# A change to a kernel

A Trainium2 kernel in raw Bass for eight cores. Each change is traced through the code before it is run; then its result is given, and at the end why.

## The inputs

From the reference program:

~~~python
kernel_name = 'mk_seq_postln_d1_jaxref_1024_51e3da'
def setup_inputs(seed: int = 0):
    np.random.seed(seed)
    _w = jnp.asarray
    def _L0_attn_setup():
        import jax, jax.numpy as jnp
        import numpy as np
        from jax import lax
        BATCH, LENGTH, D_MODEL = (2, 2048, 1024)
        D_STATE, D_CONV, D_INNER = (16, 4, 2048)
        key = jax.random.key(seed)
        ks = jax.random.split(key, 9)
        s = 0.02
        return {'x': jax.random.normal(ks[0], (BATCH, LENGTH, D_MODEL), jnp.float32), 'W_in': jax.random.normal(ks[1], (D_MODEL, 2 * D_INNER), jnp.float32) * s, 'conv_w': jax.random.normal(ks[2], (D_INNER, 1, D_CONV), jnp.float32) * s, 'conv_b': jax.random.normal(ks[3], (D_INNER,), jnp.float32) * s, 'W_xproj': jax.random.normal(ks[4], (D_INNER, 2 * D_STATE), jnp.float32) * s, 'W_dt': jax.random.normal(ks[5], (D_INNER, D_INNER), jnp.float32) * s, 'b_dt': jax.random.normal(ks[6], (D_INNER,), jnp.float32) * s, 'A_log': jnp.log(jnp.arange(1, D_STATE + 1, dtype=jnp.float32)), 'D_param': jnp.ones((D_INNER,), jnp.float32), 'W_out': jax.random.normal(ks[7], (D_INNER, D_MODEL), jnp.float32) * s}
    _L0_attn_in = _L0_attn_setup()
    def _L0_ffn_setup():
        import jax, jax.numpy as jnp
        import numpy as np
        TOP_K = 2
        key = jax.random.key(seed)
        ks = jax.random.split(key, 8)
        B, S, D = (2, 2048, 1024)
        N_r, N_s = (16, 2)
        u = jax.random.normal(ks[0], (B, S, D), dtype=jnp.float32)
        centroids = jax.random.normal(ks[1], (N_r, D), dtype=jnp.float32)
        expert_biases = jnp.zeros((N_r,), dtype=jnp.float32)
        Wr = jax.random.normal(ks[2], (N_r, D, D), dtype=jnp.float32) * (1.0 / np.sqrt(D))
        br = jax.random.normal(ks[3], (N_r, D), dtype=jnp.float32) * 0.01
        Ws = jax.random.normal(ks[4], (N_s, D, D), dtype=jnp.float32) * (1.0 / np.sqrt(D))
        bs = jax.random.normal(ks[5], (N_s, D), dtype=jnp.float32) * 0.01
        return {'u': u, 'centroids': centroids, 'expert_biases': expert_biases, 'Wr': Wr, 'br': br, 'Ws': Ws, 'bs': bs}
    _L0_ffn_in = _L0_ffn_setup()
    _d = {
        "L0_attn_x": _L0_attn_in["x"],
        "L0_attn_W_in": _L0_attn_in["W_in"],
        "L0_attn_conv_w": _L0_attn_in["conv_w"],
        "L0_attn_conv_b": _L0_attn_in["conv_b"],
        "L0_attn_W_xproj": _L0_attn_in["W_xproj"],
        "L0_attn_W_dt": _L0_attn_in["W_dt"],
        "L0_attn_b_dt": _L0_attn_in["b_dt"],
        "L0_attn_A_log": _L0_attn_in["A_log"],
        "L0_attn_D_param": _L0_attn_in["D_param"],
        "L0_attn_W_out": _L0_attn_in["W_out"],
        "L0_ffn_centroids": _L0_ffn_in["centroids"],
        "L0_ffn_expert_biases": _L0_ffn_in["expert_biases"],
        "L0_ffn_Wr": _L0_ffn_in["Wr"],
        "L0_ffn_br": _L0_ffn_in["br"],
        "L0_ffn_Ws": _L0_ffn_in["Ws"],
        "L0_ffn_bs": _L0_ffn_in["bs"],
    }
    _x0 = _d["L0_attn_x"]
    _d["L0_attn_x"] = jax.random.normal(jax.random.fold_in(jax.random.key(seed), 1), (4, 4096, 1024), dtype=_x0.dtype)
    del _x0
    return _d
~~~

## The kernel

This version passes the check below. Parts that the changes do not touch are left out, as marked.

~~~python
import contextlib
import numpy as np
import concourse.bass as bass
import concourse.mybir as mybir
from concourse.bass_utils import run_bass_kernel_spmd
F32 = mybir.dt.float32
BF16 = mybir.dt.bfloat16
I32 = mybir.dt.int32
ALU = mybir.AluOpType
AF = mybir.ActivationFunctionType
AX = mybir.AxisListType
D = 1024
C2 = 2048
NST = 16
TV = 4096
TA = 256
NCH = TV // TA
UW = 2 * TA
NU = 128
CT = C2 // 128
DT = D // 128
NEXP = 16
EPS = 1e-5
SPLIT = 11
NTX = 2 * SPLIT
NJX = 2 * NTX * 128 // 256
NBX = (2 * NTX * 128 + 16 * 255) // 256
NX = 3
NCV = 2
NDT = 2
RD = 10
RU = 12
RB = 4
RY = 6
RS = 3
RG = 3
LAG = 3
POOL_N = (2, 5, 8, 11, 14)
def tasks_at(nk, pk, k, u):
    out = []
    t = k + 1
    if t < nk:
        if u < 64 and u % 8 == 1:
            out.append(("xi", t, u // 8, 2))
        if u < 64 and u % 8 == 5:
            out.append(("cv", t, u // 8, 2))
        if u == 66:
            out.append(("bc", t, 0, 2))
        if k >= 0 and u >= 72 and (u - 72) % 7 == 0:
            out.append(("dt", t, (u - 72) // 7, 1))
    if k == 0 and u % 16 == 8 and u < 112:
        out.append(("dt", 0, u // 16 + 1, 2))
    if t < nk:
        if k >= 0 and u >= 69 and (u - 69) % 7 == 0 and u < 125:
            out.append(("dt", t, (u - 69) // 7, 0))
        if k < 0 and u == 69:
            out.append(("dt", t, 0, 2))
        if t >= pk and u == 124:
            out.append(("rs", t, 0, 2))
    if k >= pk and u in (10, 26, 42, 58, 74, 89, 109):
        out.append(("rs", k, (10, 26, 42, 58, 74, 89, 109).index(u) + 1, 2))
    return out
# ... lines 63 to 81 left out
        self.r0 = pk * NU
        self.cd, self.cp = [], []
        d = q = 0
        for i in range(self.n):
            self.cd.append(d)
            self.cp.append(q)
            if i >= self.r0:
                if i % NST in POOL_N:
                    q += 1
                else:
                    d += 1
        self.nd, self.np = d, q
def build_nc():
    nc = bass.Bass("TRN2", target_bir_lowering=False)
    es = contextlib.ExitStack()
    nc._es = es
    dm = lambda n, s, t, k="ExternalInput": nc.dram_tensor(n, s, t, kind=k).ap()
    role_t = dm("role", [1, 1], I32)
    x_f = dm("x_f", [NCH, 128, DT * TA], F32)
    W_inx = dm("W_inx", [16, 128, 2 * 8 * 128], F32)
    convd = dm("convd", [8, 128, 2 * 4 * 128], F32)
    W_dtx = dm("W_dtx", [8, 128, 2 * CT * 128], F32)
# ... lines 104 to 114 left out
    tcon_f = dm("tcon_f", [128, 32 + NJX + NBX + 1], F32)
    tokid_i = dm("tokid_i", [128, NTX], I32)
    spk = "Internal"
    x_bf = dm("x_bf", [NCH, 128, DT * TA], BF16, spk)
    Wi_bf = dm("Wi_bf", [16, 128, 2048], BF16, spk)
    cv_bf = dm("cv_bf", [8, 128, 1024], BF16, spk)
    Wd_bf = dm("Wd_bf", [8, 128, 4096], BF16, spk)
    Wo_bf = dm("Wo_bf", [128, CT * D], BF16, spk)
    g_sp = dm("g_sp", [SPLIT, 128, CT * TA], BF16, spk)
    bc_hbm = dm("bc_hbm", [NCH, 32, TA], F32, spk)
    Wr_bf = dm("Wr_bf", [NEXP * 128, DT * D], BF16, spk)
    ids_hbm_x = dm("ids_hbm", [NEXP * NTX * 64, 2], I32, spk)
    x1_hbm = dm("x1_hbm", [NTX * 128, D], BF16, spk)
    y_hbm = dm("y_hbm", [NBX * 256, D], F32, spk)
    o = dm("o", [NTX * 128, D], F32, "ExternalOutput")
    PP = es.enter_context(nc.psum_tensor("PP", [128, 4096], F32))
    pb = [PP[:, i * 512:(i + 1) * 512] for i in range(8)]
    S = lambda n: es.enter_context(nc.semaphore(n))
    s_const = S("s_const")
# ... lines 134 to 151 left out
    s_bcw = S("s_bcw")
    s_gst = [S(f"s_gst{i}") for i in range(RG)]
    s_mm = S("s_mm")
    s_ev = S("s_ev")
    s_halo = S("s_halo")
    s_u = S("s_u")
    s_xib = S("s_xib")
    s_e = S("s_e")
    s_d = S("s_d")
    s_sr = S("s_sr")
    s_dA = S("s_dA")
    s_keep = S("s_keep")
    s_dbu = S("s_dbu")
    s_scan = S("s_scan")
    s_du = S("s_du")
    s_ymd = S("s_ymd")
    s_ymp = S("s_ymp")
    s_ya = S("s_ya")
    s_gate = S("s_gate")
    t_lc = S("t_lc")
    t_cc = S("t_cc")
    t_ce = S("t_ce")
# ... lines 174 to 217 left out
    def program(R, pl):
        esF = contextlib.ExitStack()
        NK, PK = pl.nk, pl.pk
        NN, R0 = pl.n, pl.r0
        USE, SLOT, STEP = pl.use, pl.slot, pl.step
        NPAIR = 8 * (NK - PK)
        NTT = 2 * (NK - PK)
        TCAP = NTT * 128
        NBLK = (2 * TCAP + 16 * 255) // 256
        NJ = 2 * TCAP // 256
        ids_hbm = ids_hbm_x[0:NEXP * TCAP // 2]
        sid128 = es.enter_context(nc.sbuf_tensor(f"sid128{R}", [128, 128], F32))
        sf = lambda n, s, t: esF.enter_context(nc.sbuf_tensor(n + R, s, t))
        colt = sf("colt", [128, 3 * CT + NST], F32)
        negA = sf("negA", [128, NST], F32)
# ... lines 233 to 240 left out
        u_b = [sf(f"u{i}", [128, UW], F32) for i in range(RU)]
        d_b = [sf(f"d{i}", [128, UW], F32) for i in range(RD)]
        du = [sf(f"du{i}", [128, UW], F32) for i in range(2)]
        dBu = [sf(f"dBu{i}", [128, UW], F32) for i in range(RB)]
        ym = [sf(f"ym{i}", [128, UW], F32) for i in range(RY)]
        hS = [sf(f"hS{i}", [128, UW], F32) for i in range(2)]
        sres = [sf(f"sres{i}", [128, UW], F32) for i in range(RS)]
        g_b = [sf(f"g{i}", [128, UW], BF16) for i in range(RG)]
        bcl = [sf(f"bcl{i}", [128, UW], F32) for i in range(NST)]
        bcst = [sf(f"bcst{i}", [32, TA], F32) for i in range(2)]
        carry = sf("carry", [128, 2 * NU], F32)
        cvb_c = colt[:, 0:CT]
        bdt_c = colt[:, CT:2 * CT]
        Dp_c = colt[:, 2 * CT:3 * CT]
        Alog = colt[:, 3 * CT:3 * CT + NST]
        xr3 = xiraw[:].rearrange("p (c n) -> p c n", n=TA + 3)
        half = lambda ap: ap.rearrange("p (c t) -> p c t", t=TA)
        decay = pb[0:2]
        hP = pb[2:5]
        yP = pb[5]
        dense = pb[6:8]
        def h_at(i):
            if i >= R0 and i % NST in POOL_N:
                return hS[pl.cp[i] % 2][:]
            return hP[i % 3]
        def ym_wait(e, i):
            if i % NST in POOL_N:
                e.wait_ge(s_ymp, pl.cp[i] + 1)
            else:
                e.wait_ge(s_ymd, pl.cd[i] + 1)
        def pool_front(ge):
            cast = lambda dst, src, sem: ge.dma_start(out=dst, in_=src).then_inc(sem, 16)
            flat = lambda ap: ap.rearrange("a p c -> (a p) c")
            wide = lambda ap: ap.rearrange("a p (h c) -> (a p h) c", c=2048)
# ... lines 275 to 288 left out
            for k in range(3, NK):
                cast(x_bf[k], x_f[k], c_xr)
            def make_dbu(i):
                q, n = i // NST, i % NST
                if n == 0:
                    ge.wait_ge(s_du, q + 1)
                ge.wait_ge(s_bc[n], 16 * (i // NU + 1))
                if i >= RB:
                    ge.wait_ge(s_scan, i - RB + 1)
                ge.tensor_tensor(half(dBu[i % RB][:]), half(du[q % 2][:]),
                                 bcl[n][:, 0:TA].rearrange("p (o t) -> p o t", o=1).broadcast_to([128, 2, TA]),
                                 ALU.mult).then_inc(s_dbu, 1)
            def make_ym(i):
                ge.wait_ge(s_scan, i + 1)
                if i - R0 >= RY:
                    ge.wait_ge(s_ya, i - R0 - RY + 1)
                ge.tensor_tensor(half(ym[i % RY][:]), half(h_at(i)),
                                 bcl[i % NST][:, TA:].rearrange("p (o t) -> p o t", o=1).broadcast_to([128, 2, TA]),
                                 ALU.mult).then_inc(s_ymp, 1)
            make_dbu(0)
            make_dbu(1)
# ... lines 310 to 326 left out
        def sp_front(sy):
# ... lines 328 to 343 left out
            def load_wx(j):
                kind, k, p = pl.seq["x"][j]
                if j >= NX:
                    sy.wait_ge(s_mm, USE[pl.seq["x"][j - NX]] + 1)
                if kind == "xi" and k == 0:
                    sy.wait_ge(c_wi[p // 2], 16)
                if kind == "rs" and k == PK:
                    sy.wait_ge(c_rs, 64)
                sy.dma_start(out=wx[j % NX][:],
                             in_=Wi_bf[p + (8 if kind == "rs" else 0)]).then_inc(s_wx[j % NX], 16)
            def load_wcv(j):
                kind, k, p = pl.seq["cv"][j]
                if j >= NCV:
                    sy.wait_ge(s_mm, USE[pl.seq["cv"][j - NCV]] + 1)
                if k == 0:
                    sy.wait_ge(c_cv[p // 4], 16)
                sy.dma_start(out=wcv[j % NCV][:], in_=cv_bf[p]).then_inc(s_wcv[j % NCV], 16)
            def load_wdt(j):
                kind, k, p = pl.seq["dt"][j]
                if j >= NDT:
                    sy.wait_ge(s_mm, USE[pl.seq["dt"][j - NDT]] + 1)
                if k == 0:
                    sy.wait_ge(c_dt[p // 2], 16)
                sy.dma_start(out=wdt[j % NDT][:], in_=Wd_bf[p]).then_inc(s_wdt[j % NDT], 16)
            def store_bc(k):
                sy.wait_ge(s_ev, USE[("bc", k, 0)] + 1)
                sy.dma_start(out=bc_hbm[k], in_=bcst[k % 2][:]).then_inc(s_bcw, 16)
            def load_bc(k, n):
                sy.wait_ge(s_bcw, 16 * (k + 1))
                i = (k - 1) * NU + 7 * NST + n
                if k >= 1:
                    sy.wait_ge(s_dbu, i + 1)
                    if i >= R0:
                        ym_wait(sy, i)
                if k >= PK:
                    sy.dma_start(out=bcl[n][:].rearrange("p (j t) -> p j t", t=TA),
                                 in_=bc_hbm[k].rearrange("(j n) t -> n j t", n=NST)[n:n + 1]
                                 .broadcast_to([128, 2, TA])).then_inc(s_bc[n], 16)
                else:
                    sy.dma_start(out=bcl[n][:, 0:TA],
                                 in_=bc_hbm[k][n:n + 1, :].broadcast_to([128, TA])).then_inc(s_bc[n], 16)
            def store_g(r):
                k, p = PK + r // 8, r % 8
                sy.wait_ge(s_gate, r + 1)
                sy.dma_start(out=g_sp[k - PK][:, p * UW:(p + 1) * UW], in_=g_b[r % RG][:]).then_inc(s_gst[r % RG], 16)
            act[0].append((load_x, 0))
            for j in range(len(pl.seq["x"])):
                act[0 if j < NX else STEP[pl.seq["x"][j - NX]] + 1].append((load_wx, j))
            for j in range(len(pl.seq["cv"])):
                act[0 if j < NCV else STEP[pl.seq["cv"][j - NCV]] + 1].append((load_wcv, j))
            for j in range(len(pl.seq["dt"])):
                act[50 if j < NDT else STEP[pl.seq["dt"][j - NDT]] + 1].append((load_wdt, j))
            act[64].append((load_x, 1))
            for k in range(NK):
                act[k * NU + 71].append((store_bc, k))
                if k + 2 < NK:
                    act[(k + 1) * NU + 112].append((load_x, k + 2))
                for n in range(NST):
                    act[k * NU + (76 if k == 0 else 116 + n)].append((load_bc, k, n))
            for r in range(NPAIR):
                act[NU + R0 + NST * (r + 1) + 8].append((store_g, r))
            for todo in act:
                for f, *a in todo:
                    f(*a)
        def pe_front(te):
# ... lines 409 to 454 left out
            def sum_y(i):
                q, n = i // NST, i % NST
                r = (i - R0) // NST
                ym_wait(te, i)
                if n == 0 and r >= 1:
                    te.wait_ge(s_gate, r)
# ... lines 461 to 478 left out
        def act_front(se):
            se.wait_ge(s_const, 32)
            se.activation(out=negA[:], in_=Alog, func=AF.Exp).then_inc(s_expA, 1)
            se.wait_ge(s_negA, 1)
            se.wait_ge(s_init, 2)
            def evac(key):
# ... lines 485 to 489 left out
                if kind == "xi":
# ... lines 491 to 493 left out
                    se.activation(out=xr3[:, 2 * p:2 * p + 2, 3:3 + TA], in_=half(b),
                                  func=AF.Copy).then_inc(s_ev, 1)
                if kind == "cv":
                    if q >= RU:
                        se.wait_ge(s_du, q - RU + 1)
                        i = NST * (q - RU)
                        if i >= R0:
                            se.wait_ge(s_ya, i - R0 + 1)
                        se.wait_ge(s_xib, q - RU + 1)
                    for c in range(2):
                        ct = 2 * p + c
                        ins = se.activation(out=u_b[q % RU][:, c * TA:(c + 1) * TA],
                                            in_=b[:, c * TA:(c + 1) * TA],
                                            func=AF.Identity, bias=cvb_c[:, ct:ct + 1])
                    ins.then_inc(s_ev, 1)
                if kind == "bc":
                    if k >= 2:
                        se.wait_ge(s_bcw, 16 * (k - 1))
                    se.activation(out=bcst[k % 2][:], in_=b[0:32, 0:TA], func=AF.Copy).then_inc(s_ev, 1)
                    if k + 1 < NK:
                        se.wait_ge(s_mm, USE[("cv", k, 7)] + 1)
                        se.activation(out=xr3[:, :, 0:3], in_=xr3[:, :, TA:TA + 3],
                                      func=AF.Copy).then_inc(s_halo, 1)
                if kind == "dt":
                    if q >= RD:
                        se.wait_ge(s_du, q - RD + 1)
                        se.wait_ge(s_dA, NST * (q - RD + 1))
                    for c in range(2):
                        ct = 2 * p + c
                        ins = se.activation(out=d_b[q % RD][:, c * TA:(c + 1) * TA],
                                            in_=b[:, c * TA:(c + 1) * TA],
                                            func=AF.Exp, bias=bdt_c[:, ct:ct + 1])
                    ins.then_inc(s_ev, 1)
                    se.wait_ge(s_ev, t + 1)
                    se.activation(out=d_b[q % RD][:], in_=d_b[q % RD][:], func=AF.Ln,
                                  bias=1.0).then_inc(s_d, 1)
                if kind == "rs":
                    r = 8 * (k - PK) + p
                    if r >= RS:
                        se.wait_ge(s_gate, r - RS + 1)
                    se.activation(out=sres[r % RS][:], in_=b, func=AF.Copy).then_inc(s_ev, 1)
            def silu_u(q):
                se.wait_ge(s_ev, USE[("cv", q // 8, q % 8)] + 1)
                se.activation(out=u_b[q % RU][:], in_=u_b[q % RU][:], func=AF.Silu).then_inc(s_u, 1)
            def cast_u(q):
                k, p = q // 8, q % 8
                if k >= 2:
                    se.wait_ge(s_mm, USE[("dt", k - 2, 7)] + 1)
                se.wait_ge(s_u, q + 1)
                se.activation(out=xib[k % 2][:, p * UW:(p + 1) * UW], in_=u_b[q % RU][:],
                              func=AF.Copy).then_inc(s_xib, 1)
            def silu_res(r):
                se.wait_ge(s_ev, USE[("rs", PK + r // 8, r % 8)] + 1)
                se.activation(out=sres[r % RS][:], in_=sres[r % RS][:], func=AF.Silu).then_inc(s_sr, 1)
            def make_decay(i):
                q, n = i // NST, i % NST
                if n == 0:
                    se.wait_ge(s_d, SLOT[("dt", q // 8, q % 8)] + 1)
                if i >= 2:
                    se.wait_ge(s_scan, i - 1)
                se.activation(out=decay[i % 2], in_=d_b[q % RD][:], func=AF.Exp,
                              scale=negA[:, n:n + 1]).then_inc(s_dA, 1)
            def keep_carry(i):
                se.wait_ge(s_scan, i + 1)
                c = 2 * (i % NU)
                se.activation(out=carry[:, c:c + 2].rearrange("p (c o) -> p c o", o=1),
                              in_=half(h_at(i))[:, :, TA - 1:TA], func=AF.Copy).then_inc(s_keep, 1)
            for g in range((NK + 1) * NU):
                k, u = g // NU - 1, g % NU
                i = g - NU
                if i == 0:
                    make_decay(0)
                if i >= 0 and i + 1 < NN:
                    make_decay(i + 1)
                if i >= 1:
                    keep_carry(i - 1)
                if g >= LAG:
                    for kind, tk, p, part in pl.at[g - LAG]:
                        if part != 0:
                            evac((kind, tk, p))
                if k + 1 < NK and u < 65 and u % 16 == 0 and u > 0:
                    q = 8 * (k + 1) + 2 * (u // 16 - 1)
                    silu_u(q)
                    silu_u(q + 1)
                if k >= PK and u % 16 == 0 and u > 0:
                    silu_res(8 * (k - PK) + u // 16)
                if k + 1 < NK and u < 65 and u % 16 == 0 and u > 0:
                    cast_u(q)
                    cast_u(q + 1)
                if k + 1 >= PK and k + 1 < NK and u == 127:
                    silu_res(8 * (k + 1 - PK))
            keep_carry(NN - 1)
        def dve_front(ve):
            ve.memset(xr3[:, :, 0:3], 0.0).then_inc(s_halo, 1)
            ve.memset(carry[:], 0.0).then_inc(s_init, 1)
            ve.wait_ge(s_expA, 1)
            ve.tensor_scalar_mul(negA[:], negA[:], -1.0).then_inc(s_negA, 1)
            for ct in range(CT):
                dg = ve.tensor_scalar(diagD[:, ct * 128:(ct + 1) * 128], sid128[:], Dp_c[:, ct:ct + 1], None, ALU.mult)
            dg.then_inc(s_init, 1)
            ve.wait_ge(s_init, 2)
            def make_du(q):
                ve.wait_ge(s_u, q + 1)
                ve.wait_ge(s_d, SLOT[("dt", q // 8, q % 8)] + 1)
                if q >= 2:
                    ve.wait_ge(s_dbu, NST * (q - 1))
                ve.tensor_tensor(du[q % 2][:], d_b[q % RD][:], u_b[q % RU][:], ALU.mult).then_inc(s_du, 1)
            def scan(i):
                ve.wait_ge(s_dbu, i + 1)
                ve.wait_ge(s_dA, i + 1)
                if i >= 3:
                    ve.wait_ge(s_keep, i - 2)
                if i >= R0:
                    if i % NST in POOL_N:
                        if pl.cp[i] >= 2:
                            ve.wait_ge(s_ymp, pl.cp[i] - 1)
                    elif i >= R0 + 3 and pl.cd[i - 2] > 0:
                        ve.wait_ge(s_ymd, pl.cd[i - 2])
                c0 = 2 * (i % NU)
                h = h_at(i)
                for c in range(2):
                    sc = ve.tensor_tensor_scan(out=h[:, c * TA:(c + 1) * TA],
                                               data0=decay[i % 2][:, c * TA:(c + 1) * TA],
                                               data1=dBu[i % RB][:, c * TA:(c + 1) * TA],
                                               initial=carry[:, c0 + c:c0 + c + 1],
                                               op0=ALU.mult, op1=ALU.add)
                sc.then_inc(s_scan, 1)
            def make_ym(i):
                ve.wait_ge(s_scan, i + 1)
                ve.wait_ge(s_keep, i + 1)
                ve.wait_ge(s_bc[i % NST], 16 * (i // NU + 1))
                if i - R0 >= RY:
                    ve.wait_ge(s_ya, i - R0 - RY + 1)
                ve.tensor_tensor(half(ym[i % RY][:]), half(h_at(i)),
                                 bcl[i % NST][:, TA:].rearrange("p (o t) -> p o t", o=1).broadcast_to([128, 2, TA]),
                                 ALU.mult).then_inc(s_ymd, 1)
            def gate(r):
                ve.wait_ge(s_ya, NST * (r + 1))
                ve.wait_ge(s_sr, r + 1)
                if r >= RG:
                    ve.wait_ge(s_gst[r % RG], 16 * (r // RG))
                ve.tensor_tensor(g_b[r % RG][:], yP, sres[r % RS][:], ALU.mult).then_inc(s_gate, 1)
            make_du(0)
            for i in range(NN):
                q, n = i // NST, i % NST
                scan(i)
                j = i - 2
                if j >= R0 and j % NST not in POOL_N:
                    make_ym(j)
                if n == 12 and i + 4 < NN:
                    make_du(q + 1)
                if n == 6 and i - NST >= R0:
                    gate((i - R0) // NST - 1)
            for j in range(NN - 2, NN):
                if j % NST not in POOL_N:
                    make_ym(j)
            gate(NPAIR - 1)
        def front_done(e):
            e.wait_ge(s_gate, NPAIR)
            for i in range(RG):
                e.wait_ge(s_gst[i], 16 * ((NPAIR - i + RG - 1) // RG))
            e.wait_ge(s_keep, NN)
            e.wait_ge(s_ya, NN - R0)
            e.wait_ge(s_mm, len(USE))
            e.wait_ge(s_ev, len(USE))
# ... lines 659 to 662 left out
        NSUB = 2 * NBLK
        def alloc_tail():
            st = lambda n, s, t: tl.setdefault(n, esT.enter_context(nc.sbuf_tensor(n + R, s, t)))
# ... lines 666 to 705 left out
            sp = lambda n, s, t: tl.setdefault(n, esP.enter_context(nc.sbuf_tensor(n + R, s, t)))
# ... lines 707 to 720 left out
        def alloc_blocks():
            sq = lambda n, s, t: tl.setdefault(n, esB.enter_context(nc.sbuf_tensor(n + R, s, t)))
            for i in range(3):
                sq(f"we{i}", [128, DT * D], BF16)
                sq(f"xg{i}", [128, 2 * D], BF16)
                sq(f"bT{i}", [128, D], BF16)
                sq(f"ys{i}", [128, 2 * D], F32)
            for i in range(4):
                sq(f"idt{i}", [128, 2], I32)
        def sp_tail1(sy):
            sy.dma_start(out=tl["tcon"][:], in_=tcon_f).then_inc(t_lc, 16)
            sy.dma_start(out=tl["tokid"][:], in_=tokid_i).then_inc(t_lc, 16)
            sy.dma_start(out=tl["ebb"][:], in_=eb.broadcast_to([128, NST])).then_inc(t_lc, 16)
            sy.dma_start(out=tl["trif"][:], in_=tri_f).then_inc(t_lc, 16)
            sy.dma_start(out=tl["rbias"][:], in_=rb_f).then_inc(t_lc, 16)
            def load_g(c):
                if c >= 2:
                    sy.wait_ge(t_op, 2 * (c - 1))
                sy.dma_start(out=tl[f"gch{c % 2}"][:], in_=g_sp[c]).then_inc(t_g[c % 2], 16)
            def load_x1(i):
                if i >= 3:
                    sy.wait_ge(t_r, i - 2)
                sy.dma_start(out=tl[f"xt{i % 3}"][:],
                             in_=xtok[i * 128:(i + 1) * 128]).then_inc(t_x[i % 3], 16)
# ... lines 745 to 768 left out
        def pool_tail1(ge):
            ge.dma_start(out=tl["cent"][:], in_=centT).then_inc(t_ce, 16)
            ge.wait_ge(t_lc, 80)
            ge.wait_ge(t_idz, 16)
            for i in range(NTT):
                ge.wait_ge(t_ps, i + 1)
                for s in range(2):
                    ge.indirect_dma_start(
                        out=ids_hbm.rearrange("a (c o) -> (a c) o", o=1),
                        out_offset=bass.IndirectOffsetOnAxis(
                            ap=tl["posi"][:, 2 * i + s:2 * i + s + 1], axis=0),
                        in_=tl["tokid"][:, i:i + 1], in_offset=None).then_inc(t_sc, 16)
        def pe_tail1(te):
            for i in range(NTT + 2):
# ... lines 783 to 847 left out
        def act_tail1(se):
            se.wait_ge(t_lc, 80)
            se.activation(out=tl["idb"][:], in_=sid128[:], func=AF.Copy).then_inc(t_cc, 1)
            se.activation(out=tl["trib"][:], in_=tl["trif"][:], func=AF.Copy).then_inc(t_cc, 1)
            se.wait_ge(t_zero, 1)
            for i in range(NTT + 1):
                if i >= 1:
                    j = i - 1
                    se.wait_ge(t_tr, j + 1)
                    if j >= 3:
                        se.wait_ge(t_sh, j - 2)
                    se.activation(out=tl[f"x1T{j % 3}"][:], in_=pb[4].bitcast(BF16), func=AF.Copy).then_inc(t_xt, 1)
                if i < NTT:
                    c = i % 2
# ... lines 862 to 864 left out
                    se.activation(out=tl["lnv"][:, c:c + 1], in_=tl["mv"][:, 2 * c + 1:2 * c + 2], func=AF.Ln,
                                  bias=tl["epsc"][:]).then_inc(t_y0, 1)
                    se.wait_ge(t_y0, 2 * i + 1)
                    se.activation(out=tl["y0"][:, c:c + 1], in_=tl["lnv"][:, c:c + 1], func=AF.Exp,
                                  scale=-0.5).then_inc(t_y0, 1)
                    se.wait_ge(t_nm, i + 1)
                    se.activation(out=tl["acc"][:, i * D:(i + 1) * D], in_=tl[f"r{c}"][:], func=AF.Identity,
                                  scale=tl["rs4"][:, 2 * c:2 * c + 1],
                                  bias=tl["rs4"][:, 2 * c + 1:2 * c + 2]).then_inc(t_xn, 1)
                    if i >= 2:
                        se.wait_ge(t_x1[c], 16 * (i // 2))
                        se.wait_ge(t_tr, i - 1)
                    se.activation(out=tl[f"x1b{c}"][:], in_=tl[f"r{c}"][:], func=AF.Identity,
                                  scale=tl["rs2"][:, 2 * c:2 * c + 1],
                                  bias=tl["rs2"][:, 2 * c + 1:2 * c + 2]).then_inc(t_xb, 1)
                if i >= 1:
                    j = i - 1
# ... lines 882 to 885 left out
                    se.activation(out=tl["ex"][:, c * NST:(c + 1) * NST], in_=tl["lg"][:, c * NST:(c + 1) * NST],
                                  func=AF.Exp, bias=tl["nmx"][:, c:c + 1]).then_inc(t_ex, 1)
        def dve_tail1(ve):
            tcon = tl["tcon"]
# ... lines 890 to 905 left out
            def sum_ws(q):
                ve.wait_ge(t_ws[q % 2], 32 * (q // 2 + 1))
                ve.tensor_tensor(tl["wsum"][:, q * D:(q + 1) * D], tl[f"wsa{q % 2}"], tl[f"wsb{q % 2}"],
                                 ALU.add).then_inc(t_wsum, 1)
            for q in range(8):
                sum_ws(q)
            for i in range(NTT + 2):
                c = i % 2
                if i < NTT:
# ... lines 915 to 918 left out
                    ve.tensor_tensor(tl[f"r{c}"][:], PP[:, c * 1024:(c + 1) * 1024], tl[f"xt{i % 3}"][:],
                                     ALU.add).then_inc(t_r, 1)
                    ve.wait_ge(t_r, i + 1)
                    ve.bn_stats(tl["stat"][:, 12 * c:12 * c + 6], tl[f"r{c}"][:, 0:512]).then_inc(t_v, 1)
# ... lines 923 to 929 left out
                if i >= 1:
                    ve.wait_ge(t_b5, i)
                    if i >= 2:
# ... lines 933 to 935 left out
                        ve.tensor_copy(tl["gts"][:, (j % 2) * 128:(j % 2) * 128 + 128], pb[5][0:18, 128:256])
                        ve.tensor_tensor(tl["rk"][:], pb[5][:, 16:32], etc_, ALU.add).then_inc(t_v, 1)
                        v += 1
                    if i <= NTT:
                        q = (i - 1) % 2
                        lg = tl["lg"][:, q * NST:(q + 1) * NST]
                        if i >= 3:
                            ve.wait_ge(t_ex, i - 2)
                        ve.tensor_tensor(lg, pb[5][:, 0:16], tl["ebb"][:], ALU.add).then_inc(t_r5, 1)
                    else:
                        ve.tensor_copy(tl["cnt"][:, 0:16], pb[5][:, 32:48]).then_inc(t_r5, 1)
                if i < NTT:
# ... lines 948 to 953 left out
                    ve.scalar_tensor_tensor(out=yn[:, 1:2], in0=tl["mv"][:, 2 * c + 1:2 * c + 2], scalar=EPS,
                                            in1=yn[:, 0:1], op0=ALU.add, op1=ALU.mult).then_inc(t_v, 1)
                    v += 1
                    ve.wait_ge(t_v, v)
                    ve.tensor_scalar(yn[:, 2:3], yn[:, 1:2], -0.5, 1.5, ALU.mult, ALU.add).then_inc(t_v, 1)
                    v += 1
                    ve.wait_ge(t_v, v)
# ... lines 961 to 972 left out
                if 1 <= i <= NTT:
# ... lines 974 to 982 left out
                    ve.wait_ge(t_v, v)
                    ve.tensor_scalar(tl["nmx"][:, q:q + 1], mm[:, 0:1], -1.0, None, ALU.mult).then_inc(t_mx, 1)
                    ve.scalar_tensor_tensor(out=tm[:, 0:NST], in0=lg, scalar=mm[:, 0:1], in1=w16,
                                            op0=ALU.is_ge, op1=ALU.mult).then_inc(t_v, 1)
# ... lines 987 to 990 left out
                    ve.wait_ge(t_v, v)
                    ve.tensor_scalar(oh1, w16, mm[:, 1:2], None, ALU.is_equal).then_inc(t_v, 1)
                    v += 1
                    ve.wait_ge(t_v, v)
                    ve.scalar_tensor_tensor(out=tm[:, NST:2 * NST], in0=oh1, scalar=-1.0e30, in1=lg,
                                            op0=ALU.mult, op1=ALU.add).then_inc(t_v, 1)
                    v += 1
                    ve.wait_ge(t_v, v)
# ... lines 999 to 1007 left out
                    ve.wait_ge(t_v, v)
                    ve.tensor_scalar(oh2, w16, mm[:, 3:4], None, ALU.is_equal).then_inc(t_v, 1)
                    v += 1
                    ve.wait_ge(t_v, v)
                    ve.tensor_tensor(tl["msel"][:, j * NST:(j + 1) * NST], oh1, oh2, ALU.add).then_inc(t_v, 1)
                    ve.wait_ge(t_ex, j + 1)
                    ex = tl["ex"][:, q * NST:(q + 1) * NST]
                    ve.tensor_reduce(mm[:, 4:5], ex, AX.X, ALU.add).then_inc(t_v, 1)
                    v += 2
                    ve.wait_ge(t_v, v)
                    ve.tensor_tensor(tl["macc"][:, (j + 1) * NST:(j + 2) * NST], tl["macc"][:, j * NST:(j + 1) * NST],
                                     tl["msel"][:, j * NST:(j + 1) * NST], ALU.add).then_inc(t_v, 1)
                    ve.reciprocal(mm[:, 5:6], mm[:, 4:5]).then_inc(t_v, 1)
                    v += 2
                    ve.wait_ge(t_v, v)
                    ve.tensor_scalar(tm[:, NST:2 * NST], ex, mm[:, 5:6], None, ALU.mult).then_inc(t_v, 1)
                    v += 1
                    ve.wait_ge(t_v, v)
# ... lines 1026 to 1034 left out
                    ve.tensor_reduce(tl["gate"][:, 2 * j:2 * j + 2],
                                     tl["ptmp"][:, 0:2 * NST].rearrange("p (s e) -> p s e", e=NST),
                                     AX.X, ALU.add).then_inc(t_rt, 1)
                if i >= 2:
                    j = i - 2
# ... lines 1040 to 1048 left out
                    ve.tensor_reduce(tl["pos"][:, 2 * j:2 * j + 2],
                                     tl["ptmp"][:, 0:2 * NST].rearrange("p (s e) -> p s e", e=NST),
                                     AX.X, ALU.add).then_inc(t_v, 1)
                    v += 1
                    ve.wait_ge(t_v, v)
# ... lines 1054 to 1057 left out
                    ve.scalar_tensor_tensor(out=acc, in0=PP[:, 3072:4096], scalar=0.5, in1=acc,
                                            op0=ALU.mult, op1=ALU.add).then_inc(t_ac, 1)
            cnt = tl["cnt"]
            nb = cnt[:, 16:32]
# ... lines 1062 to 1070 left out
            ve.wait_ge(t_v, v)
            ve.tensor_reduce(nb, cj, AX.X, ALU.add).then_inc(t_v, 1)
            v += 1
            ve.wait_ge(t_v, v)
            ve.tensor_tensor_scan(out=incl, data0=tl["one16"][:], data1=nb, initial=0.0,
                                  op0=ALU.mult, op1=ALU.add).then_inc(t_v, 1)
            v += 1
            ve.wait_ge(t_v, v)
# ... lines 1079 to 1088 left out
            ve.wait_ge(t_v, v)
            ve.tensor_reduce(e_, cb3, AX.X, ALU.add).then_inc(t_v, 1)
            v += 1
            ve.wait_ge(t_v, v)
            ve.tensor_tensor(cb3, cb3, br_(nb, NBLK, NST), ALU.mult).then_inc(t_v, 1)
            ve.tensor_scalar(w_, e_, 128.0, None, ALU.mult).then_inc(t_v, 1)
            v += 2
            ve.wait_ge(t_v, v)
            ve.tensor_reduce(s_, cb3, AX.X, ALU.add).then_inc(t_v, 1)
            ve.tensor_scalar(tl["widx"][:], w_, pcol, None, ALU.add).then_inc(t_v, 1)
            v += 2
            ve.wait_ge(t_v, v)
            ve.tensor_tensor(a_, bidx, s_, ALU.subtract).then_inc(t_v, 1)
            v += 1
            ve.wait_ge(t_v, v)
            ve.tensor_scalar(a_, a_, 128.0, None, ALU.mult).then_inc(t_v, 1)
            v += 1
            ve.wait_ge(t_v, v)
            ve.scalar_tensor_tensor(out=b_, in0=w_, scalar=float(TCAP // 256), in1=a_,
                                    op0=ALU.mult, op1=ALU.add).then_inc(t_v, 1)
            v += 1
            ve.wait_ge(t_v, v)
            ve.tensor_scalar(b_, b_, float(8 * TCAP - 128), None, ALU.min).then_inc(t_v, 1)
            v += 1
            ve.wait_ge(t_v, v)
# ... lines 1114 to 1139 left out
            def ids(b):
                if b >= 4:
                    ge.wait_ge(t_xg[(b - 4) % 3], 32 * ((b - 4) // 3 + 1))
                ge.indirect_dma_start(
                    out=tl[f"idt{b % 4}"][:], out_offset=None, in_=ids_hbm,
                    in_offset=bass.IndirectOffsetOnAxis(ap=tl["idix"][:, b:b + 1], axis=0),
                ).then_inc(t_id[b % 4], 16)
# ... lines 1147 to 1178 left out
        PAIR = (0, 2, 6)
        def pe_blocks(te):
            def tr(n):
                b, s = n // 2, n % 2
                if s == 0:
                    te.wait_ge(t_xg[b % 3], 32 * (b // 3 + 1))
                if n >= 2:
                    te.wait_ge(t_bx, n - 1)
                for q in range(DT):
                    mm = te.transpose(pb[4 + s].bitcast(BF16)[:, q * 128:(q + 1) * 128],
                                      tl[f"xg{b % 3}"][:, s * D + q * 128:s * D + (q + 1) * 128], tl["idb"][:])
                mm.then_inc(t_bt, 1)
# ... lines 1191 to 1287 left out
        def sp_blocks(sy):
            for b in range(NBLK):
                sy.wait_ge(t_be, 2 * b + 2)
                sy.dma_start(out=y_hbm[b * 256:(b + 1) * 256].rearrange("(p s) c -> p (s c)", s=2),
                             in_=tl[f"ys{b % 3}"][:]).then_inc(t_ys[b % 3], 16)
            for i in range(NTT):
                sy.wait_ge(t_fo, i + 1)
                sy.dma_start(out=o[i * 128:(i + 1) * 128], in_=tl[f"ob{i % 3}"]).then_inc(t_os[i % 3], 16)
            for i in range(3):
                sy.wait_ge(t_os[i], 16 * ((NTT - i + 2) // 3))
# ... lines 1298 to 1322 left out
    first = Plan(SPLIT, 0)
    second = Plan(NCH, SPLIT)
    blk = es.enter_context(nc.Block())
    def emit(_):
        role = nc.values_load(role_t[0:1, 0:1], min_val=0, max_val=1,
                              skip_runtime_bounds_check_because="the launch passes 0 or 1")
        with nc.If(role == 0):
            program("a", first)
        with nc.Else():
            program("b", second)
# ... lines 1333 to 1335 left out
def kernel(L0_attn_x, L0_attn_W_in, L0_attn_conv_w, L0_attn_conv_b,
# ... lines 1337 to 1340 left out
    B = x.shape[0]
# ... lines 1342 to 1371 left out
    for c in range(8):
# ... lines 1373 to 1375 left out
        tcon = np.tile(row, (128, 1))
# ... lines 1377 to 1396 left out
~~~

## The check

Each version is built for the chip and then run in the instruction-level simulator with its race detector on. The run must end, and the outputs must be finite and agree with the reference within bounds. A version can fail by a data race, a semaphore race, a deadlock, NaN or inf, wrong values, a read of memory that it has not written, or a refusal by the build. The simulator fills memory that was never written with NaN and refuses most reads of bytes that still belong to an earlier tile. The race detector takes semaphore waits and drains, with what follows from them, as order. Queue order serves between TensorE's matmuls and transposes, except in the row-tile case below; on another engine it does not order a compute instruction's write after an earlier compute instruction's read, whatever the distance. It also counts as data races, when nothing orders them, two engines on one PSUM bank and 32-partition quadrant, reads included; two matmuls from different row tiles of one tiling mode into one bank and quadrant; and two Pool instructions in which different Q7 cores both read or both write the same 16 partitions, the cores being counted from each operand's start partition. A wait on an engine's compute instruction covers its earlier compute instructions. Most reads of SBUF or PSUM bytes last written under another tensor's name are refused, padding included.

## Change 1, to the kernel above

~~~diff
--- before.py
+++ after.py
@@ -35,7 +35,7 @@
 RS = 3
 RG = 3
 LAG = 3
-POOL_N = (2, 5, 8, 11, 14)
+POOL_N = (1, 4, 6, 9, 12, 14)
 def tasks_at(nk, pk, k, u):
     out = []
     t = k + 1
@@ -91,6 +91,12 @@
                 else:
                     d += 1
         self.nd, self.np = d, q
+        self.hslot, self.hprev, held = [], [], {}
+        for i in range(self.n):
+            b = i % 5 if i < self.r0 else 3 + self.cp[i] % 2 if i % NST in POOL_N else self.cd[i] % 3
+            self.hslot.append(b)
+            self.hprev.append(held.get(b))
+            held[b] = i
 def build_nc():
     nc = bass.Bass("TRN2", target_bir_lowering=False)
     es = contextlib.ExitStack()
@@ -161,6 +167,11 @@
     s_sr = S("s_sr")
     s_dA = S("s_dA")
     s_keep = S("s_keep")
+    s_ln = S("s_ln")
+    s_first = S("s_first")
+    s_fp = S("s_fp")
+    s_put = S("s_put")
+    s_b0 = [S(f"s_b0{i}") for i in range(2)]
     s_dbu = S("s_dbu")
     s_scan = S("s_scan")
     s_du = S("s_du")
@@ -247,6 +258,10 @@
         sres = [sf(f"sres{i}", [128, UW], F32) for i in range(RS)]
         g_b = [sf(f"g{i}", [128, UW], BF16) for i in range(RG)]
         bcl = [sf(f"bcl{i}", [128, UW], F32) for i in range(NST)]
+        b0 = [sf(f"b0{i}", [128, NST], F32) for i in range(2)]
+        e0 = sf("e0", [128, RD * 2 * NST], F32)
+        fpart = sf("fpart", [128, 4 * NST], F32)
+        first = [sf(f"first{i}", [128, 2 * NST], F32) for i in range(2)]
         bcst = [sf(f"bcst{i}", [32, TA], F32) for i in range(2)]
         carry = sf("carry", [128, 2 * NU], F32)
         cvb_c = colt[:, 0:CT]
@@ -255,14 +270,15 @@
         Alog = colt[:, 3 * CT:3 * CT + NST]
         xr3 = xiraw[:].rearrange("p (c n) -> p c n", n=TA + 3)
         half = lambda ap: ap.rearrange("p (c t) -> p c t", t=TA)
+        rest = lambda ap: half(ap)[:, :, 1:TA]
+        pairs = lambda ap: ap.rearrange("p (n c) -> p n c", c=2)
         decay = pb[0:2]
         hP = pb[2:5]
         yP = pb[5]
         dense = pb[6:8]
         def h_at(i):
-            if i >= R0 and i % NST in POOL_N:
-                return hS[pl.cp[i] % 2][:]
-            return hP[i % 3]
+            b = pl.hslot[i]
+            return hP[b] if b < 3 else hS[b - 3][:]
         def ym_wait(e, i):
             if i % NST in POOL_N:
                 e.wait_ge(s_ymp, pl.cp[i] + 1)
@@ -295,8 +311,8 @@
                 ge.wait_ge(s_bc[n], 16 * (i // NU + 1))
                 if i >= RB:
                     ge.wait_ge(s_scan, i - RB + 1)
-                ge.tensor_tensor(half(dBu[i % RB][:]), half(du[q % 2][:]),
-                                 bcl[n][:, 0:TA].rearrange("p (o t) -> p o t", o=1).broadcast_to([128, 2, TA]),
+                ge.tensor_tensor(rest(dBu[i % RB][:]), rest(du[q % 2][:]),
+                                 bcl[n][:, 1:TA].rearrange("p (o t) -> p o t", o=1).broadcast_to([128, 2, TA - 1]),
                                  ALU.mult).then_inc(s_dbu, 1)
             def make_ym(i):
                 ge.wait_ge(s_scan, i + 1)
@@ -368,6 +384,12 @@
             def store_bc(k):
                 sy.wait_ge(s_ev, USE[("bc", k, 0)] + 1)
                 sy.dma_start(out=bc_hbm[k], in_=bcst[k % 2][:]).then_inc(s_bcw, 16)
+            def load_b0(k):
+                sy.wait_ge(s_bcw, 16 * (k + 1))
+                if k >= 2:
+                    sy.wait_ge(s_first, 8 * (k - 1))
+                sy.dma_start(out=b0[k % 2][:],
+                             in_=bc_hbm[k][0:NST, 0:1].rearrange("n o -> o n").broadcast_to([128, NST])).then_inc(s_b0[k % 2], 16)
             def load_bc(k, n):
                 sy.wait_ge(s_bcw, 16 * (k + 1))
                 i = (k - 1) * NU + 7 * NST + n
@@ -396,6 +418,7 @@
             act[64].append((load_x, 1))
             for k in range(NK):
                 act[k * NU + 71].append((store_bc, k))
+                act[k * NU + 73].append((load_b0, k))
                 if k + 2 < NK:
                     act[(k + 1) * NU + 112].append((load_x, k + 2))
                 for n in range(NST):
@@ -526,7 +549,13 @@
                     ins.then_inc(s_ev, 1)
                     se.wait_ge(s_ev, t + 1)
                     se.activation(out=d_b[q % RD][:], in_=d_b[q % RD][:], func=AF.Ln,
-                                  bias=1.0).then_inc(s_d, 1)
+                                  bias=1.0).then_inc(s_ln, 1)
+                    se.wait_ge(s_ln, SLOT[key] + 1)
+                    for c in range(2):
+                        ins = se.activation(out=pairs(e0[:, (q % RD) * 32:(q % RD + 1) * 32])[:, :, c],
+                                            in_=negA[:], func=AF.Exp,
+                                            scale=d_b[q % RD][:, c * TA:c * TA + 1])
+                    ins.then_inc(s_d, 1)
                 if kind == "rs":
                     r = 8 * (k - PK) + p
                     if r >= RS:
@@ -551,8 +580,17 @@
                     se.wait_ge(s_d, SLOT[("dt", q // 8, q % 8)] + 1)
                 if i >= 2:
                     se.wait_ge(s_scan, i - 1)
-                se.activation(out=decay[i % 2], in_=d_b[q % RD][:], func=AF.Exp,
+                se.activation(out=rest(decay[i % 2]), in_=rest(d_b[q % RD][:]), func=AF.Exp,
                               scale=negA[:, n:n + 1]).then_inc(s_dA, 1)
+            def put_first(i):
+                q, n = i // NST, i % NST
+                if n == 0:
+                    se.wait_ge(s_first, q + 1)
+                if i >= RB:
+                    se.wait_ge(s_scan, i - RB + 1)
+                se.activation(out=half(dBu[i % RB][:])[:, :, 0:1],
+                              in_=first[q % 2][:, 2 * n:2 * n + 2].rearrange("p (c o) -> p c o", o=1),
+                              func=AF.Copy).then_inc(s_put, 1)
             def keep_carry(i):
                 se.wait_ge(s_scan, i + 1)
                 c = 2 * (i % NU)
@@ -563,8 +601,12 @@
                 i = g - NU
                 if i == 0:
                     make_decay(0)
+                    put_first(0)
+                    put_first(1)
                 if i >= 0 and i + 1 < NN:
                     make_decay(i + 1)
+                if i >= 0 and i + 2 < NN:
+                    put_first(i + 2)
                 if i >= 1:
                     keep_carry(i - 1)
                 if g >= LAG:
@@ -585,6 +627,8 @@
             keep_carry(NN - 1)
         def dve_front(ve):
             ve.memset(xr3[:, :, 0:3], 0.0).then_inc(s_halo, 1)
+            for b in range(2):
+                ve.memset(half(decay[b])[:, :, 0:1], 0.0)
             ve.memset(carry[:], 0.0).then_inc(s_init, 1)
             ve.wait_ge(s_expA, 1)
             ve.tensor_scalar_mul(negA[:], negA[:], -1.0).then_inc(s_negA, 1)
@@ -598,26 +642,33 @@
                 if q >= 2:
                     ve.wait_ge(s_dbu, NST * (q - 1))
                 ve.tensor_tensor(du[q % 2][:], d_b[q % RD][:], u_b[q % RU][:], ALU.mult).then_inc(s_du, 1)
+            def make_first(q):
+                k = q // 8
+                ve.wait_ge(s_b0[k % 2], 16 * (k // 2 + 1))
+                if q >= 8:
+                    ve.wait_ge(s_keep, NST * (q - 7))
+                if q >= 2:
+                    ve.wait_ge(s_put, NST * (q - 1))
+                ve.tensor_tensor(fpart[:, 0:32], e0[:, (q % RD) * 32:(q % RD + 1) * 32],
+                                 carry[:, (q % 8) * 32:(q % 8 + 1) * 32], ALU.mult).then_inc(s_fp, 1)
+                ve.wait_ge(s_du, q + 1)
+                ve.tensor_tensor(pairs(fpart[:, 32:64]),
+                                 b0[k % 2][:].rearrange("p (n o) -> p n o", o=1).broadcast_to([128, NST, 2]),
+                                 half(du[q % 2][:])[:, :, 0].rearrange("p (o c) -> p o c", o=1).broadcast_to([128, NST, 2]),
+                                 ALU.mult).then_inc(s_fp, 1)
+                ve.wait_ge(s_fp, 2 * q + 2)
+                ve.tensor_tensor(first[q % 2][:], fpart[:, 0:32], fpart[:, 32:64], ALU.add).then_inc(s_first, 1)
             def scan(i):
                 ve.wait_ge(s_dbu, i + 1)
                 ve.wait_ge(s_dA, i + 1)
-                if i >= 3:
-                    ve.wait_ge(s_keep, i - 2)
-                if i >= R0:
-                    if i % NST in POOL_N:
-                        if pl.cp[i] >= 2:
-                            ve.wait_ge(s_ymp, pl.cp[i] - 1)
-                    elif i >= R0 + 3 and pl.cd[i - 2] > 0:
-                        ve.wait_ge(s_ymd, pl.cd[i - 2])
-                c0 = 2 * (i % NU)
-                h = h_at(i)
-                for c in range(2):
-                    sc = ve.tensor_tensor_scan(out=h[:, c * TA:(c + 1) * TA],
-                                               data0=decay[i % 2][:, c * TA:(c + 1) * TA],
-                                               data1=dBu[i % RB][:, c * TA:(c + 1) * TA],
-                                               initial=carry[:, c0 + c:c0 + c + 1],
-                                               op0=ALU.mult, op1=ALU.add)
-                sc.then_inc(s_scan, 1)
+                ve.wait_ge(s_put, i + 1)
+                p = pl.hprev[i]
+                if p is not None:
+                    ve.wait_ge(s_keep, p + 1)
+                    if p >= R0:
+                        ym_wait(ve, p)
+                ve.tensor_tensor_scan(out=h_at(i), data0=decay[i % 2], data1=dBu[i % RB][:], initial=0.0,
+                                      op0=ALU.mult, op1=ALU.add).then_inc(s_scan, 1)
             def make_ym(i):
                 ve.wait_ge(s_scan, i + 1)
                 ve.wait_ge(s_keep, i + 1)
@@ -634,6 +685,7 @@
                     ve.wait_ge(s_gst[r % RG], 16 * (r // RG))
                 ve.tensor_tensor(g_b[r % RG][:], yP, sres[r % RS][:], ALU.mult).then_inc(s_gate, 1)
             make_du(0)
+            make_first(0)
             for i in range(NN):
                 q, n = i // NST, i % NST
                 scan(i)
@@ -642,6 +694,8 @@
                     make_ym(j)
                 if n == 12 and i + 4 < NN:
                     make_du(q + 1)
+                if n == 13 and i + 3 < NN:
+                    make_first(q + 1)
                 if n == 6 and i - NST >= R0:
                     gate((i - R0) // NST - 1)
             for j in range(NN - 2, NN):
~~~

### Trace

1. The diff, hunk by hunk.
- `POOL_N` goes from five to six of sixteen states.
- `Plan` gains `hslot`/`hprev`: five h slots, 0-2 being PSUM banks 2-4 and 3-4 being `hS`.
- New semaphores: `s_ln`, `s_first`, `s_fp`, `s_put`, `s_b0[2]`.
- New SBUF: `b0`, `e0`, `fpart`, `first`; 128+1280+256+256 = 1920 bytes per partition.
- `h_at` reads `hslot`; `rest` and `pairs` are views.
- Pool `make_dbu` writes columns 1..255 of each half.
- SP gains `load_b0` at slot k*NU+73.
- ACT: `e0` follows Ln, `s_d` moves to it; decay skips column 0; `put_first` fills dBu column 0.
- DVE: decay column 0 memset, `make_first`, one 512-long scan with new waits.

2. Arithmetic. The scan restarts at column 256 only if decay there is 0. `ve.memset(half(decay[b])[:, :, 0:1], 0.0)` writes columns 0 and 256 of banks 0 and 1, and `make_decay` writes only `rest`. State there is 0*state + dBu column 0. That column is `e0*carry + b0*du[0]`, with e0 = exp(negA[n]*delta[0]), which equals the former first step. The carry index 2*(i%128)+c equals (q%8)*32+2n+c, matching `pairs`. Rows 0..15 of `bc_hbm` are B, as `load_bc` takes row n for `bcl[:, 0:TA]`. Values agree.

3. Are the decay memsets ordered? They carry no increment, but the carry memset and `dg` behind them increment `s_init`; ACT and DVE both wait for 2. A wait on an engine's compute instruction covers its earlier compute instructions, so writer and reader are ordered. The memset is fp32 into PSUM, which the Trainium skill's PSUM page allows VectorE to write (4-byte dtypes).

4. Slots. DVE states are 0,2,3,5,7,8,10,11,13,15; pool states 1,4,6,9,12,14.
- R0=0: i=5 has cd=3, slot 0, hprev=0. i=11 has cd=7, slot 1, hprev=7. i=19 has hprev 15. The gap is at least 4.
- Pool: i=6, cp=2, slot 3, hprev=1; i=17, hprev 12; i=20, hprev 14. The gap is at least 5.
- Second role, R0=1408: i=1408 takes slot 0, last held by 1405; 1409 takes slot 3, held by 1403; 1410 slot 1, held by 1406; 1411 slot 2, held by 1407; 1412 slot 4, held by 1404.
Each scan waits `s_keep >= p+1` and, for p>=R0, the ym count. Pool reads `h_at` only for pool states with i>=R0, all in `hS`, so GpSimd never sees PSUM.

5. Can the DVE wait on its own `s_ymd` hang? `make_ym(p)` is issued in iteration p+2, and p<=i-4, so it is already in the queue. `s_keep` p+1 comes from ACT step p+1, at most i-2 even at 1408/1405, while `make_decay(i)` comes at step i-1. Closed.

6. ACT against DVE. ACT step i does `make_decay(i+1)` (scan i-1), `put_first(i+2)` (scan i-2), `keep_carry(i-1)`. At i=14, `put_first(16)` waits `s_first >= 2`, from `make_first(1)` in DVE iteration 13. That iteration needs decay 13 (step 12), put 13 (step 11) and, for `make_ym(11)`, keep 11 (step 12): all earlier than step 14. `make_du(1)` in iteration 12 needs the dt of p=1, issued at u=8 and evacuated at ACT i=11. Later chunks have dt by u=121+3. At the end, n==13 requires i+3<NN, so no further pair is made; `put_first` stops at NN-1. No cycle.

7. Start. `put_first(0)` at ACT g=128 waits `make_first(0)`, which waits `s_b0[0] >= 16`. SP issues that load at slot 73 after `s_bcw >= 16`; the store waits the bc evacuation of ACT g=69. No dependence on g=128 appears.

8. Single-buffered `fpart`: does anything order `make_first(q+1)`'s write behind `make_first(q)`'s last read? Its own `s_put >= NST*q` proves only `make_first(q-1)`. However `scan(16q)` lies between on the DVE and waits `s_put >= 16q+1`; `put_first(16q)` waited `s_first >= q+1`. The chain DVE to ACT to DVE orders it. For q=0, `scan(0)` does this. The read of both halves follows `s_fp >= 2q+2`.

9. Other reuse.
- `first[q%2]`: `s_put >= 16(q-1)` covers all reads of pair q-2.
- `e0` slot at q>=10: ACT passed `s_first >= q-9` in `put_first(16(q-10))` long before, and the `s_dA` count at the rewrite is later still. Reads are ordered before the rewrite.
- `e0` reads `d_b` after `s_ln`, so Ln output is complete.
- `du[q%2]`: read in `make_first(q)`, rewritten by `make_du(q+2)`; the chain of step 8 comes between.
- `carry`: read for q=8 needs `s_keep >= 16`, all of pair 0; the overwrite by `keep_carry(16q)` waits a scan queued behind `make_first(q)`.
- `b0`: load k waits `s_first >= 8(k-1)`, the last reader of k-2. Each parity semaphore has one DMA in flight.

10. dBu is written by two engines. Pool writes columns 1..255 and 257..511, ACT columns 0 and 256: disjoint bytes. Both wait `s_scan >= i-3` from i=4, and the scan waits both `s_dbu` and `s_put`. All 512 columns are written before each scan.

11. Pool state 6 with RY=6: `make_ym(16r+6)` needs `s_ya` to include sum 16r, which waits gate(r-1), in DVE iteration 16r+6. That gate needs sums through 16r-1 and scan 16r+6, whose dBu precedes this ym on Pool. No circle is visible. The Pool loop's order and `sum_y` placement are left out; the ring distance of six is unchanged.

12. Legality. `pairs(...)[:, :, c]` is [128,16] against `negA` [128,16], with a [128,1] scale, legal for ScalarE. The DVE products are [128,16,2] fp32 in SBUF with step-0 broadcasts. The `b0` DMA has a strided last dimension; the Trainium skill's DMA page says this costs one descriptor per element: slow, not illegal. 2048 elements stay far under 65,535 per engine. Inner `first` is local to `program`, so the outer Plan survives. The space total cannot be formed; growth is small.

13. Shutdown. `front_done` waits `s_keep >= NN`; that keep follows the last scan, which covers the last `make_first`, and `s_put`. Every new buffer is idle by then.

14. Forecast: a pass. The riskiest new access is the single `fpart` rewritten on the DVE each pair, closed by `ve.wait_ge(s_put, i + 1)` in `scan(16q)` together with `se.wait_ge(s_first, q + 1)`. Residual risk lies in the unseen Pool order, total space, and the builder's view of the strided load.

Verdict before the run: it passes the check (chance of passing: 83 in 100).

### Result

The version was refused by the build.

~~~text
ValueError: Your last dimension for bc_hbm ap.ap=[[0, 128], [256, 16]] isn't contiguous! This results in O(n) DMAs for 1 element each. Fix or silence with `dma_start(..., allow_slow_non_contiguous=True)` or `with nc.allow_non_contiguous_dma(reason=...)`, which add [1, 1] padding
  line 1384, in emit: program("a", first)
  line 1353, in program: sp_front(nc.sync)
  line 430, in sp_front: f(*a)
  line 391, in load_b0: sy.dma_start(out=b0[k % 2][:],
~~~

## Trying a fix

The build refuses the load in `load_b0`. The message gives the source's pattern on `bc_hbm` as `[[0, 128], [256, 16]]`: 128 broadcast copies, then 16 elements spaced 256 apart. Change 1 made that pattern with `bc_hbm[k][0:NST, 0:1].rearrange("n o -> o n")`. One row of `bc_hbm[k]` holds TA = 256 floats, so turning column 0 into the last dimension leaves a step of 256, one element per descriptor. Step 12 took this for slow but legal; the builder raises ValueError. A repair without the override can end the pattern in a run of step 1. Keeping n as a middle dimension and fetching columns 0 and 1 of each row does so; `make_first` then takes the first of each two. A separate packed scratch would need another store and count. The other printed additions contain no DMA.

~~~diff
--- before.py
+++ after.py
@@ -259,5 +259,5 @@
         g_b = [sf(f"g{i}", [128, UW], BF16) for i in range(RG)]
         bcl = [sf(f"bcl{i}", [128, UW], F32) for i in range(NST)]
-        b0 = [sf(f"b0{i}", [128, NST], F32) for i in range(2)]
+        b0 = [sf(f"b0{i}", [128, 2 * NST], F32) for i in range(2)]
         e0 = sf("e0", [128, RD * 2 * NST], F32)
         fpart = sf("fpart", [128, 4 * NST], F32)
@@ -389,6 +389,7 @@
                 if k >= 2:
                     sy.wait_ge(s_first, 8 * (k - 1))
-                sy.dma_start(out=b0[k % 2][:],
-                             in_=bc_hbm[k][0:NST, 0:1].rearrange("n o -> o n").broadcast_to([128, NST])).then_inc(s_b0[k % 2], 16)
+                sy.dma_start(out=b0[k % 2][:].rearrange("p (n w) -> p n w", w=2),
+                             in_=bc_hbm[k][0:NST, 0:2].rearrange("(o n) w -> o n w", o=1)
+                             .broadcast_to([128, NST, 2])).then_inc(s_b0[k % 2], 16)
             def load_bc(k, n):
                 sy.wait_ge(s_bcw, 16 * (k + 1))
@@ -654,5 +655,5 @@
                 ve.wait_ge(s_du, q + 1)
                 ve.tensor_tensor(pairs(fpart[:, 32:64]),
-                                 b0[k % 2][:].rearrange("p (n o) -> p n o", o=1).broadcast_to([128, NST, 2]),
+                                 b0[k % 2][:].rearrange("p (n w) -> p n w", w=2)[:, :, 0:1].broadcast_to([128, NST, 2]),
                                  half(du[q % 2][:])[:, :, 0].rearrange("p (o c) -> p o c", o=1).broadcast_to([128, NST, 2]),
                                  ALU.mult).then_inc(s_fp, 1)
~~~

The source becomes `[[0, 128], [256, 16], [1, 2]]`, whose last dimension is contiguous, and the destination is a full row of 32 floats. `make_first` still reads column 0 of each B row, so values and waits stay as traced. The two buffers grow by 128 bytes per partition in all, which should fit although the space total is not printed. The build stopped early, so a race, a deadlock or a refusal in the later new code may still show. Chance of passing: 77 in 100.

The patched version passed the check.

The run confirms that the build accepts the new source pattern and that the rest of change 1, which the refusal had hidden, passes the check; it was not run on a chip. The patch cures the refusal without the override and adds no wait. It gives up a little: 2048 short runs remain, now two floats each, the second never read, and `b0` doubles. No other printed load needs mending.

## Why change 1 failed

The rule is the builder's: in raw Bass, without the named opt-in, it refuses a DMA whose last dimension is not contiguous. The Trainium skill's page on DMA gives the cost, one descriptor per element, and advises a contiguous last dimension. Before the change the loads from `bc_hbm` in `load_bc` kept t last, a run of step 1, so the rule was met.

On a chip. The build refuses this version, so no program exists and nothing reaches a chip.

The trace in hindsight. Step 12 saw the pattern and closed it with "slow, not illegal": a remark about cost was taken as permission. Step 14 even listed "the builder's view of the strided load" as a residual risk, yet the odds did not follow it. The count of 2048 elements in step 12 is right (128 times 16) but answers only the descriptor limit; the patched version still has 2048 runs and passes.

Step 12's "[128,16,2]" with step-0 broadcasts fits only the second DVE product; the first, into `fpart[:, 0:32]`, is flat and has no broadcast, which changes nothing in the outcome.

To carry over. When a change adds or reshapes a `dma_start`, as one that picks a column of a row-major DRAM tensor, write out the [step, count] pairs of each side: in raw Bass, a last dimension of count above 1 whose step skips over elements, as 256 does here, without the opt-in the message names, is refused by the build, so a known cost in descriptors does not settle that the load is legal.
